# A change to a kernel

A Trainium2 kernel in Tile. Each change is traced through the code before it is run; then its result is given, and at the end why.

## The kernel

This version passes the check below.

~~~python
import math
from contextlib import ExitStack
import concourse.bass as bass
import concourse.tile as tile
from concourse import mybir
from concourse.masks import make_identity
from concourse._compat import with_exitstack
F32 = mybir.dt.float32
AF = mybir.ActivationFunctionType
ALU = mybir.AluOpType
P = 128
EPS = 1e-5
ALPHA = 0.2
NEG = -1000000000.0
MASKED = -1e30
MIN_INIT = 3e38
@with_exitstack
def kernel_body(
    ctx: ExitStack,
    tc: tile.TileContext,
    x: bass.AP,
    xt: bass.AP,
    adj: bass.AP,
    w: bass.AP,
    wt: bass.AP,
    a: bass.AP,
    wqt: bass.AP,
    wkt: bass.AP,
    wvt: bass.AP,
    wot: bass.AP,
    bq: bass.AP,
    bk: bass.AP,
    bv: bass.AP,
    bo: bass.AP,
    out: bass.AP,
):
    nc = tc.nc
    B, N, F = x.shape
    F1 = w.shape[1]
    H = 8
    D = F // H
    NB = N // P
    FC = F // P
    OC = F1 // P
    NP = H // 2
    SCALE = 1.0 / math.sqrt(D)
    assert math.frexp(SCALE)[0] == 0.5 and D == 64
    const = ctx.enter_context(tc.tile_pool(name="const", bufs=1))
    io = ctx.enter_context(tc.tile_pool(name="io", bufs=1))
    act = ctx.enter_context(tc.tile_pool(name="act", bufs=1))
    prob = ctx.enter_context(tc.tile_pool(name="prob", bufs=2))
    small = ctx.enter_context(tc.tile_pool(name="small", bufs=4))
    ps_s = ctx.enter_context(tc.tile_pool(name="ps_s", bufs=3, space=bass.MemoryType.PSUM))
    ps_t = ctx.enter_context(tc.tile_pool(name="ps_t", bufs=2, space=bass.MemoryType.PSUM))
    ps_m = ctx.enter_context(tc.tile_pool(name="ps_m", bufs=3, space=bass.MemoryType.PSUM))
    ident = const.tile([P, P], F32, name="ident")
    make_identity(nc, ident)
    eps = const.tile([P, 1], F32, name="eps")
    nc.gpsimd.memset(eps, EPS)
    w_sb = const.tile([P, FC, F1 + 1], F32, name="w_sb")
    wn_sb = const.tile([P, FC, P], F32, name="wn_sb")
    mask0 = const.tile([P, NB, N], F32, name="mask0")
    mask1 = const.tile([P, NB, N], F32, name="mask1")
    wq_sb = const.tile([P, FC, F], F32, name="wq_sb")
    wk_sb = const.tile([P, FC, F], F32, name="wk_sb")
    wv_sb = const.tile([P, FC, F], F32, name="wv_sb")
    wo_sb = const.tile([P, FC, F], F32, name="wo_sb")
    bq_sb = const.tile([P, FC], F32, name="bq_sb")
    bk_sb = const.tile([P, FC], F32, name="bk_sb")
    bv_sb = const.tile([P, F], F32, name="bv_sb")
    bo_sb = const.tile([P, F], F32, name="bo_sb")
    def load_x(b):
        xt_sb = io.tile([P, FC, N], F32, name=f"xt_{b}", tag="xt")
        nc.sync.dma_start(xt_sb, xt[b].rearrange("(c p) n -> p c n", p=P))
        x_sb = io.tile([P, NB, F], F32, name=f"x_{b}", tag="x")
        nc.sync.dma_start(x_sb, x[b].rearrange("(c p) f -> p c f", p=P))
        return xt_sb, x_sb
    nc.sync.dma_start(w_sb[:, :, :F1], w.rearrange("(c p) o -> p c o", p=P))
    loaded = {0: load_x(0)}
    wt_sb = prob.tile([P, OC, F], F32, name="wt_sb", tag="e", bufs=1)
    nc.scalar.dma_start(wt_sb, wt.rearrange("(c p) f -> p c f", p=P))
    a_sb = const.tile([P, OC, 2], F32, name="a_sb")
    nc.scalar.dma_start(a_sb, a)
    adj_sb = act.tile([P, NB, N], adj.dtype, name="adj_sb", tag="x1t")
    nc.scalar.dma_start(adj_sb, adj.rearrange("(c p) n -> p c n", p=P))
    for c in range(NB):
        nc.vector.tensor_scalar(
            mask0[:, c, :], adj_sb[:, c, :], -1.0, -NEG, ALU.add, ALU.mult
        )
        nc.vector.tensor_scalar(
            mask1[:, c, :], adj_sb[:, c, :], 0.0, MASKED, ALU.is_equal, ALU.mult
        )
    for dst, src in ((wq_sb, wqt), (wk_sb, wkt), (wv_sb, wvt), (wo_sb, wot)):
        nc.scalar.dma_start(dst, src.rearrange("(c p) d -> p c d", p=P))
    nc.gpsimd.dma_start(bq_sb, bq)
    nc.gpsimd.dma_start(bk_sb, bk)
    nc.gpsimd.dma_start(bv_sb, bv.partition_broadcast(P))
    nc.gpsimd.dma_start(bo_sb, bo.partition_broadcast(P))
    pa = ps_m.tile([P, FC, 2], F32, name="pa", tag="m")
    for c in range(FC):
        for o in range(OC):
            nc.tensor.matmul(
                pa[:, c, :],
                wt_sb[:, o, c * P : (c + 1) * P],
                a_sb[:, o, :],
                start=(o == 0),
                stop=(o == OC - 1),
            )
    nc.vector.tensor_copy(w_sb[:, :, F1 : F1 + 1], pa[:, :, 0:1])
    for c in range(FC):
        nc.vector.tensor_copy(wn_sb[:, c, :], pa[:, c, 1:2].to_broadcast([P, P]))
    def matmul_f(ps, lhs, rhs):
        for c in range(FC):
            nc.tensor.matmul(ps, lhs(c), rhs(c), start=(c == 0), stop=(c == FC - 1))
    def layernorm(z, name):
        stats = small.tile([P, NB, 6], F32, name=f"stats_{name}", tag="stats")
        mv = small.tile([P, NB, 2], F32, name=f"mv_{name}", tag="mv")
        for i in range(NB):
            nc.vector.bn_stats(stats[:, i, :], z[:, i, :])
            nc.vector.bn_aggr(mv[:, i, :], stats[:, i, :])
        rstd = small.tile([P, NB], F32, name=f"rstd_{name}", tag="rstd")
        nc.scalar.activation(rstd, mv[:, :, 1], AF.Sqrt, bias=eps)
        nc.vector.reciprocal(rstd, rstd)
        for i in range(NB):
            nc.vector.tensor_scalar(
                z[:, i, :],
                z[:, i, :],
                mv[:, i, 0:1],
                rstd[:, i : i + 1],
                ALU.subtract,
                ALU.mult,
            )
    def exp_rows(p, scores, mask, total, name):
        least = small.tile([P, 1], F32, name=f"least_{name}", tag="least")
        nc.vector.tensor_tensor_reduce(
            out=p,
            in0=scores,
            in1=mask,
            scale=-1.0,
            scalar=MIN_INIT,
            op0=ALU.add,
            op1=ALU.min,
            accum_out=least,
        )
        nc.scalar.activation(p, p, AF.Exp, bias=least, scale=-1.0, accum_out=total)
    def transpose_rows(dst, src, c, name, engine):
        pt = ps_t.tile([P, NB * P], F32, name=f"pt_{name}", tag="t")
        for i in range(NB):
            nc.tensor.transpose(
                pt[:, i * P : (i + 1) * P], src[:, i, c * P : (c + 1) * P], ident
            )
        if engine == "act":
            nc.scalar.copy(dst, pt)
        else:
            nc.vector.tensor_copy(dst, pt)
    st = {}
    def layer0_scores(b):
        xt_sb, x_sb = loaded[b]
        h_sb = act.tile([P, NB, F1 + 1], F32, name=f"h_{b}", tag="h")
        z = act.tile([P, NB, F], F32, name=f"x1_{b}", tag="x1")
        for i in range(NB):
            ph = ps_m.tile([P, F1 + 1], F32, name=f"ph_{b}_{i}", tag="m")
            matmul_f(
                ph, lambda c: xt_sb[:, c, i * P : (i + 1) * P], lambda c: w_sb[:, c, :]
            )
            nc.scalar.copy(h_sb[:, i, :], ph)
            nc.gpsimd.tensor_tensor(
                z[:, i, F1:], x_sb[:, i, F1:], h_sb[:, i, :F1], ALU.add
            )
        pn = ps_m.tile([P, N], F32, name=f"pn_{b}", tag="m")
        matmul_f(pn, lambda c: wn_sb[:, c, :], lambda c: xt_sb[:, c, :])
        e = prob.tile([P, NB, N], F32, name=f"e_{b}", tag="e", bufs=1)
        total = small.tile([P, NB], F32, name=f"tot0_{b}", tag="total", bufs=6)
        for i in range(NB):
            ei = e[:, i, :]
            nc.scalar.activation(ei, pn, AF.Identity, bias=h_sb[:, i, F1 : F1 + 1])
            nc.vector.scalar_tensor_tensor(ei, ei, ALPHA, ei, ALU.mult, ALU.max)
        for i in range(NB):
            exp_rows(e[:, i, :], e[:, i, :], mask0[:, i, :], total[:, i : i + 1], f"0_{b}_{i}")
        nc.vector.reciprocal(total, total)
        st["l0", b] = h_sb, z, e, total
    def layer0_values(b):
        x_sb = loaded.pop(b)[1]
        h_sb, z, e, total = st.pop(("l0", b))
        et = prob.tile([P, NB, N], F32, name=f"et_{b}", tag="pt")
        for j in range(NB):
            transpose_rows(et[:, j, :], e, j, f"e_{b}_{j}", "act" if j % 2 else "dve")
        for i in range(NB):
            po = ps_m.tile([P, F1], F32, name=f"po_{b}_{i}", tag="m")
            for j in range(NB):
                nc.tensor.matmul(
                    po,
                    et[:, j, i * P : (i + 1) * P],
                    h_sb[:, j, :F1],
                    start=(j == 0),
                    stop=(j == NB - 1),
                )
            nc.vector.scalar_tensor_tensor(
                z[:, i, :F1], po, total[:, i : i + 1], x_sb[:, i, :F1], ALU.mult, ALU.add
            )
        layernorm(z, f"0_{b}")
        if b + 1 < B:
            loaded[b + 1] = load_x(b + 1)
        res = act.tile([P, NB, F], F32, name=f"res_{b}", tag="res", bufs=2)
        for i in range(NB):
            nc.gpsimd.tensor_tensor(res[:, i, :], z[:, i, :], bo_sb, ALU.add)
        st["x1", b] = z
        st["res", b] = res
    def transpose_x1(b):
        z = st.pop(("x1", b))
        x1t = act.tile([P, FC, N], F32, name=f"x1t_{b}", tag="x1t")
        for c in range(FC):
            transpose_rows(x1t[:, c, :], z, c, f"x1_{b}_{c}", "act" if c % 2 else "dve")
        st["x1t", b] = x1t
    def project_qk(b, hp):
        x1t = st["x1t", b]
        cols = slice(hp * P, (hp + 1) * P)
        for what, w_t, bias in (("q", wq_sb, bq_sb), ("k", wk_sb, bk_sb)):
            ps = ps_m.tile([P, N], F32, name=f"p{what}_{b}_{hp}", tag="m")
            matmul_f(ps, lambda c: w_t[:, c, cols], lambda c: x1t[:, c, :])
            t = act.tile([P, N], F32, name=f"{what}_{b}_{hp}", tag=what, bufs=3)
            if what == "q":
                nc.vector.tensor_scalar(
                    t, ps, bias[:, hp : hp + 1], SCALE, ALU.add, ALU.mult
                )
            else:
                nc.scalar.activation(t, ps, AF.Identity, bias=bias[:, hp : hp + 1])
            st[what, b, hp] = t
    def project_v(b):
        x1t = st["x1t", b]
        v = act.tile([P, NB, F], F32, name=f"v_{b}", tag="v", bufs=2)
        for i in range(NB):
            ps = ps_m.tile([P, F], F32, name=f"pv_{b}_{i}", tag="m")
            matmul_f(
                ps, lambda c: x1t[:, c, i * P : (i + 1) * P], lambda c: wv_sb[:, c, :]
            )
            nc.vector.tensor_tensor(v[:, i, :], ps, bv_sb, ALU.add)
        st["v", b] = v
    def head_scores(b, hp):
        q, k = st.pop(("q", b, hp)), st.pop(("k", b, hp))
        heads = []
        for j in range(2):
            p = prob.tile([P, NB, N], F32, name=f"p_{b}_{hp}_{j}", tag="p", bufs=4)
            total = small.tile([P, NB], F32, name=f"tot_{b}_{hp}_{j}", tag="total", bufs=6)
            heads.append((p, total))
        for i in range(NB):
            for j, (p, total) in enumerate(heads):
                rows = slice(j * D, (j + 1) * D)
                ps = ps_s.tile([P, N], F32, name=f"ps_{b}_{hp}_{i}_{j}", tag="s")
                nc.tensor.matmul(
                    ps, q[rows, i * P : (i + 1) * P], k[rows, :], start=True, stop=True
                )
                exp_rows(
                    p[:, i, :], ps, mask1[:, i, :], total[:, i : i + 1], f"{b}_{hp}_{i}_{j}"
                )
        for p, total in heads:
            nc.vector.reciprocal(total, total)
            for i in range(NB):
                nc.vector.tensor_scalar(
                    p[:, i, :], p[:, i, :], total[:, i : i + 1], None, ALU.mult
                )
        st["p", b, hp] = [p for p, _ in heads]
    def head_values(b, hp):
        v = st["v", b]
        if hp == 0:
            st["ot", b] = act.tile([P, NP, N], F32, name=f"ot_{b}", tag="ot")
        pts = []
        for j, p in enumerate(st.pop(("p", b, hp))):
            pt = prob.tile([P, NB, N], F32, name=f"pt_{b}_{hp}_{j}", tag="pt")
            for c in range(NB):
                transpose_rows(
                    pt[:, c, :], p, c, f"p_{b}_{hp}_{j}_{c}", "act" if c % 2 else "dve"
                )
            pts.append(pt)
        po = ps_m.tile([P, N], F32, name=f"pav_{b}_{hp}", tag="m")
        for j, pt in enumerate(pts):
            head = 2 * hp + j
            for c in range(NB):
                nc.tensor.matmul(
                    po[j * D : (j + 1) * D, :],
                    v[:, c, head * D : (head + 1) * D],
                    pt[:, c, :],
                    start=(c == 0),
                    stop=(c == NB - 1),
                )
        nc.scalar.copy(st["ot", b][:, hp, :], po)
    def finish(b):
        ot, res = st.pop(("ot", b)), st.pop(("res", b))
        for i in range(NB):
            ps = ps_m.tile([P, F], F32, name=f"pf_{b}_{i}", tag="m")
            matmul_f(
                ps, lambda c: ot[:, c, i * P : (i + 1) * P], lambda c: wo_sb[:, c, :]
            )
            nc.vector.tensor_tensor(res[:, i, :], ps, res[:, i, :], ALU.add)
        layernorm(res, f"1_{b}")
        nc.sync.dma_start(out[b].rearrange("(c p) f -> p c f", p=P), res)
    layer0_scores(0)
    layer0_values(0)
    transpose_x1(0)
    project_v(0)
    project_qk(0, 0)
    before = None
    for b in range(B):
        more = b + 1 < B
        for hp in range(NP):
            head_scores(b, hp)
            if hp + 1 < NP:
                project_qk(b, hp + 1)
            if before is not None:
                head_values(*before)
            before = (b, hp)
            if hp == 0 and b > 0:
                finish(b - 1)
            if more:
                if hp == 0:
                    layer0_scores(b + 1)
                elif hp == 1:
                    layer0_values(b + 1)
                elif hp == 2:
                    transpose_x1(b + 1)
                else:
                    project_v(b + 1)
                    project_qk(b + 1, 0)
    head_values(*before)
    finish(B - 1)
def kernel(
    x,
    adj,
    L0_gnn_W,
    L0_gnn_a,
    L1_gnn_Wq,
    L1_gnn_bq,
    L1_gnn_Wk,
    L1_gnn_bk,
    L1_gnn_Wv,
    L1_gnn_bv,
    L1_gnn_Wo,
    L1_gnn_bo,
):
    import numpy as np
    import concourse.bacc as bacc
    from concourse.bass_utils import run_bass_kernel_spmd
    x, adj, W, a, Wq, bq, Wk, bk, Wv, bv, Wo, bo = (
        np.asarray(v)
        for v in (
            x, adj, L0_gnn_W, L0_gnn_a, L1_gnn_Wq, L1_gnn_bq, L1_gnn_Wk, L1_gnn_bk,
            L1_gnn_Wv, L1_gnn_bv, L1_gnn_Wo, L1_gnn_bo,
        )
    )
    laid_out = {
        "x": x,
        "xt": x.transpose(0, 2, 1),
        "adj": adj,
        "w": W,
        "wt": W.T,
        "a": a.reshape(2, -1, P).transpose(2, 1, 0),
        "wqt": Wq.T,
        "wkt": Wk.T,
        "wvt": Wv.T,
        "wot": Wo.T,
        "bq": bq.reshape(-1, P).T,
        "bk": bk.reshape(-1, P).T,
        "bv": bv,
        "bo": bo,
    }
    nc = bacc.Bacc("TRN2", target_bir_lowering=False, num_devices=1)
    arrays, args = {}, []
    for name, v in laid_out.items():
        v = np.ascontiguousarray(v)
        arrays[f"in_{name}_dram"] = v
        args.append(
            nc.dram_tensor(
                f"in_{name}_dram", v.shape, mybir.dt.from_np(v.dtype), kind="ExternalInput"
            ).ap()
        )
    args.append(nc.dram_tensor("out_0_dram", x.shape, F32, kind="ExternalOutput").ap())
    with tile.TileContext(nc) as tc:
        kernel_body(tc, *args)
    r = run_bass_kernel_spmd(nc, [arrays], core_ids=[0])
    return r.results[0]["out_0_dram"]
~~~

## The check

Each version is built for the chip and then run in the instruction-level simulator with its race detector on. The run must end, and the outputs must be finite and agree with the reference within bounds. A version can fail by a data race, a semaphore race, a deadlock, NaN or inf, wrong values, a read of memory that it has not written, or a refusal by the build. The simulator fills memory that was never written with NaN and refuses most reads of bytes that still belong to an earlier tile. Tile gives a tile its slot at its first write; tiles of one tag take their slots in the order in which the code first writes them, while other ready work may be reordered; a deadlock over slots is found when the kernel is built.

## Change 1, to the kernel above

~~~diff
--- before.py
+++ after.py
@@ -6,9 +6,11 @@
 from concourse.masks import make_identity
 from concourse._compat import with_exitstack
 F32 = mybir.dt.float32
+BF16 = mybir.dt.bfloat16
 AF = mybir.ActivationFunctionType
 ALU = mybir.AluOpType
 P = 128
+G = 32
 EPS = 1e-5
 ALPHA = 0.2
 NEG = -1000000000.0
@@ -50,24 +52,24 @@
     act = ctx.enter_context(tc.tile_pool(name="act", bufs=1))
     prob = ctx.enter_context(tc.tile_pool(name="prob", bufs=2))
     small = ctx.enter_context(tc.tile_pool(name="small", bufs=4))
-    ps_s = ctx.enter_context(tc.tile_pool(name="ps_s", bufs=3, space=bass.MemoryType.PSUM))
-    ps_t = ctx.enter_context(tc.tile_pool(name="ps_t", bufs=2, space=bass.MemoryType.PSUM))
-    ps_m = ctx.enter_context(tc.tile_pool(name="ps_m", bufs=3, space=bass.MemoryType.PSUM))
+    ps_s = ctx.enter_context(tc.tile_pool(name="ps_s", bufs=4, space=bass.MemoryType.PSUM))
+    ps_m = ctx.enter_context(tc.tile_pool(name="ps_m", bufs=4, space=bass.MemoryType.PSUM))
+    ctx.enter_context(tc.manual_schedule(engines={mybir.EngineType.PE}))
     ident = const.tile([P, P], F32, name="ident")
     make_identity(nc, ident)
     eps = const.tile([P, 1], F32, name="eps")
     nc.gpsimd.memset(eps, EPS)
-    w_sb = const.tile([P, FC, F1 + 1], F32, name="w_sb")
-    wn_sb = const.tile([P, FC, P], F32, name="wn_sb")
+    w_sb = const.tile([P, FC, F1 + 2], F32, name="w_sb")
     mask0 = const.tile([P, NB, N], F32, name="mask0")
-    mask1 = const.tile([P, NB, N], F32, name="mask1")
+    mask1 = const.tile([P, NB, N], BF16, name="mask1")
     wq_sb = const.tile([P, FC, F], F32, name="wq_sb")
     wk_sb = const.tile([P, FC, F], F32, name="wk_sb")
     wv_sb = const.tile([P, FC, F], F32, name="wv_sb")
     wo_sb = const.tile([P, FC, F], F32, name="wo_sb")
     bq_sb = const.tile([P, FC], F32, name="bq_sb")
+    bqs_sb = const.tile([P, FC], F32, name="bqs_sb")
     bk_sb = const.tile([P, FC], F32, name="bk_sb")
-    bv_sb = const.tile([P, F], F32, name="bv_sb")
+    bv_sb = const.tile([P, FC], F32, name="bv_sb")
     bo_sb = const.tile([P, F], F32, name="bo_sb")
     def load_x(b):
         xt_sb = io.tile([P, FC, N], F32, name=f"xt_{b}", tag="xt")
@@ -77,11 +79,11 @@
         return xt_sb, x_sb
     nc.sync.dma_start(w_sb[:, :, :F1], w.rearrange("(c p) o -> p c o", p=P))
     loaded = {0: load_x(0)}
-    wt_sb = prob.tile([P, OC, F], F32, name="wt_sb", tag="e", bufs=1)
+    wt_sb = prob.tile([P, OC, F], F32, name="wt_sb", tag="t", bufs=3)
     nc.scalar.dma_start(wt_sb, wt.rearrange("(c p) f -> p c f", p=P))
     a_sb = const.tile([P, OC, 2], F32, name="a_sb")
     nc.scalar.dma_start(a_sb, a)
-    adj_sb = act.tile([P, NB, N], adj.dtype, name="adj_sb", tag="x1t")
+    adj_sb = prob.tile([P, NB, N], adj.dtype, name="adj_sb", tag="t", bufs=3)
     nc.scalar.dma_start(adj_sb, adj.rearrange("(c p) n -> p c n", p=P))
     for c in range(NB):
         nc.vector.tensor_scalar(
@@ -90,12 +92,14 @@
         nc.vector.tensor_scalar(
             mask1[:, c, :], adj_sb[:, c, :], 0.0, MASKED, ALU.is_equal, ALU.mult
         )
-    for dst, src in ((wq_sb, wqt), (wk_sb, wkt), (wv_sb, wvt), (wo_sb, wot)):
+    for dst, src in ((wv_sb, wvt), (wq_sb, wqt), (wk_sb, wkt), (wo_sb, wot)):
         nc.scalar.dma_start(dst, src.rearrange("(c p) d -> p c d", p=P))
     nc.gpsimd.dma_start(bq_sb, bq)
     nc.gpsimd.dma_start(bk_sb, bk)
-    nc.gpsimd.dma_start(bv_sb, bv.partition_broadcast(P))
+    with nc.allow_non_contiguous_dma(reason="512 numbers, once"):
+        nc.gpsimd.dma_start(bv_sb, bv.rearrange("(c p) -> p c", p=P))
     nc.gpsimd.dma_start(bo_sb, bo.partition_broadcast(P))
+    nc.vector.tensor_scalar(bqs_sb, bq_sb, SCALE, None, ALU.mult)
     pa = ps_m.tile([P, FC, 2], F32, name="pa", tag="m")
     for c in range(FC):
         for o in range(OC):
@@ -106,12 +110,12 @@
                 start=(o == 0),
                 stop=(o == OC - 1),
             )
-    nc.vector.tensor_copy(w_sb[:, :, F1 : F1 + 1], pa[:, :, 0:1])
-    for c in range(FC):
-        nc.vector.tensor_copy(wn_sb[:, c, :], pa[:, c, 1:2].to_broadcast([P, P]))
+    nc.vector.tensor_copy(w_sb[:, :, F1 : F1 + 2], pa)
     def matmul_f(ps, lhs, rhs):
         for c in range(FC):
             nc.tensor.matmul(ps, lhs(c), rhs(c), start=(c == 0), stop=(c == FC - 1))
+    def psum(name):
+        return ps_m.tile([P, N], F32, name=name, tag="m")
     def layernorm(z, name):
         stats = small.tile([P, NB, 6], F32, name=f"stats_{name}", tag="stats")
         mv = small.tile([P, NB, 2], F32, name=f"mv_{name}", tag="mv")
@@ -131,7 +135,7 @@
                 ALU.mult,
             )
     def exp_rows(p, scores, mask, total, name):
-        least = small.tile([P, 1], F32, name=f"least_{name}", tag="least")
+        least = small.tile([P, 1], F32, name=f"least_{name}", tag="least", bufs=8)
         nc.vector.tensor_tensor_reduce(
             out=p,
             in0=scores,
@@ -143,186 +147,247 @@
             accum_out=least,
         )
         nc.scalar.activation(p, p, AF.Exp, bias=least, scale=-1.0, accum_out=total)
-    def transpose_rows(dst, src, c, name, engine):
-        pt = ps_t.tile([P, NB * P], F32, name=f"pt_{name}", tag="t")
-        for i in range(NB):
+    def blocks_tile(name):
+        return prob.tile([P, 4, FC, NB, G], F32, name=name, tag="t", bufs=3)
+    def transpose_blocks(t, i, src):
+        nc.vector.transpose(
+            t[:, :, :, i, :].rearrange("p r c q -> p c r q"),
+            src.rearrange("p (c r k) -> p c r k", r=4, k=G),
+        )
+    def move_blocks(dst, t, ordered):
+        for g in range(4):
+            for r in range(4):
+                part, src = slice(r * G, (r + 1) * G), t[g * G : (g + 1) * G, r]
+                if ordered:
+                    nc.sync.dma_start(
+                        dst[part].rearrange("p c (i g q) -> p (c i) g q", g=4, q=G)[:, :, g],
+                        src.rearrange("p c i q -> p (c i) q"),
+                    )
+                else:
+                    nc.sync.dma_start(
+                        dst[part, :, g * P : (g + 1) * P],
+                        src.rearrange("p c i q -> p c (i q)"),
+                    )
+    def turned(pool, name, **kw):
+        return pool.tile([P, FC, N], F32, name=name, **kw)
+    st = {}
+    def l0_project(b, i):
+        xt_sb, x_sb = loaded[b]
+        if i == 0:
+            st["h", b] = act.tile([P, NB, F1 + 2], F32, name=f"h_{b}", tag="h")
+            st["x1", b] = act.tile([P, NB, F], F32, name=f"x1_{b}", tag="x1", bufs=2)
+        h_sb, z = st["h", b], st["x1", b]
+        ph = ps_m.tile([P, F1 + 2], F32, name=f"ph_{b}_{i}", tag="m")
+        matmul_f(ph, lambda c: xt_sb[:, c, i * P : (i + 1) * P], lambda c: w_sb[:, c, :])
+        nc.scalar.copy(h_sb[:, i, :], ph)
+        nc.gpsimd.tensor_tensor(z[:, i, F1:], x_sb[:, i, F1:], h_sb[:, i, :F1], ALU.add)
+    def l0_scores(b):
+        h_sb = st["h", b]
+        pn = psum(f"pn_{b}")
+        for j in range(NB):
             nc.tensor.transpose(
-                pt[:, i * P : (i + 1) * P], src[:, i, c * P : (c + 1) * P], ident
-            )
-        if engine == "act":
-            nc.scalar.copy(dst, pt)
-        else:
-            nc.vector.tensor_copy(dst, pt)
-    st = {}
-    def layer0_scores(b):
-        xt_sb, x_sb = loaded[b]
-        h_sb = act.tile([P, NB, F1 + 1], F32, name=f"h_{b}", tag="h")
-        z = act.tile([P, NB, F], F32, name=f"x1_{b}", tag="x1")
-        for i in range(NB):
-            ph = ps_m.tile([P, F1 + 1], F32, name=f"ph_{b}_{i}", tag="m")
-            matmul_f(
-                ph, lambda c: xt_sb[:, c, i * P : (i + 1) * P], lambda c: w_sb[:, c, :]
-            )
-            nc.scalar.copy(h_sb[:, i, :], ph)
-            nc.gpsimd.tensor_tensor(
-                z[:, i, F1:], x_sb[:, i, F1:], h_sb[:, i, :F1], ALU.add
-            )
-        pn = ps_m.tile([P, N], F32, name=f"pn_{b}", tag="m")
-        matmul_f(pn, lambda c: wn_sb[:, c, :], lambda c: xt_sb[:, c, :])
-        e = prob.tile([P, NB, N], F32, name=f"e_{b}", tag="e", bufs=1)
-        total = small.tile([P, NB], F32, name=f"tot0_{b}", tag="total", bufs=6)
-        for i in range(NB):
-            ei = e[:, i, :]
-            nc.scalar.activation(ei, pn, AF.Identity, bias=h_sb[:, i, F1 : F1 + 1])
-            nc.vector.scalar_tensor_tensor(ei, ei, ALPHA, ei, ALU.mult, ALU.max)
-        for i in range(NB):
-            exp_rows(e[:, i, :], e[:, i, :], mask0[:, i, :], total[:, i : i + 1], f"0_{b}_{i}")
+                pn[:, j * P : (j + 1) * P],
+                h_sb[:, j, F1 + 1 : F1 + 2].to_broadcast([P, P]),
+                ident,
+            )
+        total = small.tile([P, NB], F32, name=f"tot0_{b}", tag="total0", bufs=2)
+        t = blocks_tile(f"et_b_{b}")
+        for i0 in range(0, NB, 2):
+            e = prob.tile([P, 2, N], F32, name=f"e_{b}_{i0}", tag="p", bufs=5)
+            for i in range(i0, i0 + 2):
+                ei = e[:, i - i0, :]
+                nc.scalar.activation(
+                    ei, pn, AF.Prelu, bias=h_sb[:, i, F1 : F1 + 1], alpha=ALPHA
+                )
+                exp_rows(ei, ei, mask0[:, i, :], total[:, i : i + 1], f"0_{b}_{i}")
+                transpose_blocks(t, i, ei)
         nc.vector.reciprocal(total, total)
-        st["l0", b] = h_sb, z, e, total
-    def layer0_values(b):
-        x_sb = loaded.pop(b)[1]
-        h_sb, z, e, total = st.pop(("l0", b))
-        et = prob.tile([P, NB, N], F32, name=f"et_{b}", tag="pt")
+        et = turned(prob, f"et_{b}", tag="pt", bufs=4)
+        move_blocks(et, t, True)
+        st["l0", b] = et, total
+    def l0_values(b, i):
+        x_sb = loaded[b][1]
+        h_sb, z = st["h", b], st["x1", b]
+        et, total = st["l0", b]
+        po = ps_m.tile([P, F1], F32, name=f"po_{b}_{i}", tag="m")
         for j in range(NB):
-            transpose_rows(et[:, j, :], e, j, f"e_{b}_{j}", "act" if j % 2 else "dve")
-        for i in range(NB):
-            po = ps_m.tile([P, F1], F32, name=f"po_{b}_{i}", tag="m")
-            for j in range(NB):
-                nc.tensor.matmul(
-                    po,
-                    et[:, j, i * P : (i + 1) * P],
-                    h_sb[:, j, :F1],
-                    start=(j == 0),
-                    stop=(j == NB - 1),
-                )
-            nc.vector.scalar_tensor_tensor(
-                z[:, i, :F1], po, total[:, i : i + 1], x_sb[:, i, :F1], ALU.mult, ALU.add
-            )
+            nc.tensor.matmul(
+                po, et[:, j, i * P : (i + 1) * P], h_sb[:, j, :F1], start=(j == 0), stop=(j == NB - 1)
+            )
+        nc.vector.scalar_tensor_tensor(
+            z[:, i, :F1], po, total[:, i : i + 1], x_sb[:, i, :F1], ALU.mult, ALU.add
+        )
+        if i == NB - 1:
+            l0_end(b)
+    def l0_end(b):
+        z = st["x1", b]
+        loaded.pop(b)
         layernorm(z, f"0_{b}")
         if b + 1 < B:
             loaded[b + 1] = load_x(b + 1)
-        res = act.tile([P, NB, F], F32, name=f"res_{b}", tag="res", bufs=2)
+        t = blocks_tile(f"x1t_b_{b}")
         for i in range(NB):
-            nc.gpsimd.tensor_tensor(res[:, i, :], z[:, i, :], bo_sb, ALU.add)
-        st["x1", b] = z
-        st["res", b] = res
-    def transpose_x1(b):
-        z = st.pop(("x1", b))
-        x1t = act.tile([P, FC, N], F32, name=f"x1t_{b}", tag="x1t")
-        for c in range(FC):
-            transpose_rows(x1t[:, c, :], z, c, f"x1_{b}_{c}", "act" if c % 2 else "dve")
+            transpose_blocks(t, i, z[:, i, :])
+        x1t = turned(act, f"x1t_{b}", tag="x1t")
+        move_blocks(x1t, t, True)
         st["x1t", b] = x1t
-    def project_qk(b, hp):
+        for i in range(NB):
+            nc.gpsimd.tensor_tensor(z[:, i, :], z[:, i, :], bo_sb, ALU.add)
+    def project(b, hp, what):
         x1t = st["x1t", b]
         cols = slice(hp * P, (hp + 1) * P)
-        for what, w_t, bias in (("q", wq_sb, bq_sb), ("k", wk_sb, bk_sb)):
-            ps = ps_m.tile([P, N], F32, name=f"p{what}_{b}_{hp}", tag="m")
-            matmul_f(ps, lambda c: w_t[:, c, cols], lambda c: x1t[:, c, :])
-            t = act.tile([P, N], F32, name=f"{what}_{b}_{hp}", tag=what, bufs=3)
-            if what == "q":
-                nc.vector.tensor_scalar(
-                    t, ps, bias[:, hp : hp + 1], SCALE, ALU.add, ALU.mult
-                )
-            else:
-                nc.scalar.activation(t, ps, AF.Identity, bias=bias[:, hp : hp + 1])
-            st[what, b, hp] = t
-    def project_v(b):
+        w_t = wq_sb if what == "q" else wk_sb
+        ps = psum(f"p{what}_{b}_{hp}")
+        matmul_f(ps, lambda c: w_t[:, c, cols], lambda c: x1t[:, c, :])
+        t = act.tile([P, N], F32, name=f"{what}_{b}_{hp}", tag=what, bufs=2)
+        if what == "q":
+            nc.scalar.activation(
+                t, ps, AF.Identity, bias=bqs_sb[:, hp : hp + 1], scale=SCALE
+            )
+        else:
+            nc.scalar.activation(t, ps, AF.Identity, bias=bk_sb[:, hp : hp + 1])
+        st[what, b, hp] = t
+    def project_v(b, i):
         x1t = st["x1t", b]
-        v = act.tile([P, NB, F], F32, name=f"v_{b}", tag="v", bufs=2)
-        for i in range(NB):
-            ps = ps_m.tile([P, F], F32, name=f"pv_{b}_{i}", tag="m")
-            matmul_f(
-                ps, lambda c: x1t[:, c, i * P : (i + 1) * P], lambda c: wv_sb[:, c, :]
-            )
-            nc.vector.tensor_tensor(v[:, i, :], ps, bv_sb, ALU.add)
-        st["v", b] = v
-    def head_scores(b, hp):
-        q, k = st.pop(("q", b, hp)), st.pop(("k", b, hp))
-        heads = []
+        v = act.tile([P, F], F32, name=f"v_{b}_{i}", tag="v", bufs=7)
+        ps = psum(f"pv_{b}_{i}")
+        matmul_f(ps, lambda c: x1t[:, c, i * P : (i + 1) * P], lambda c: wv_sb[:, c, :])
+        nc.scalar.copy(v, ps)
+        st["v", b, i] = v
+    def head_scores(b, hp, i):
+        q, k = st["q", b, hp], st["k", b, hp]
+        if i == 0:
+            st["t", b, hp] = [blocks_tile(f"t_{b}_{hp}_{j}") for j in range(2)]
+            st["tot", b, hp] = small.tile(
+                [P, NB, 2], F32, name=f"tot_{b}_{hp}", tag="total", bufs=3
+            )
+        if i % 2 == 0:
+            st["pp"] = [
+                prob.tile([P, 2, N], F32, name=f"p_{b}_{hp}_{i}_{j}", tag="p", bufs=5)
+                for j in range(2)
+            ]
+        total = st["tot", b, hp]
+        pss = []
         for j in range(2):
-            p = prob.tile([P, NB, N], F32, name=f"p_{b}_{hp}_{j}", tag="p", bufs=4)
-            total = small.tile([P, NB], F32, name=f"tot_{b}_{hp}_{j}", tag="total", bufs=6)
-            heads.append((p, total))
-        for i in range(NB):
-            for j, (p, total) in enumerate(heads):
-                rows = slice(j * D, (j + 1) * D)
-                ps = ps_s.tile([P, N], F32, name=f"ps_{b}_{hp}_{i}_{j}", tag="s")
-                nc.tensor.matmul(
-                    ps, q[rows, i * P : (i + 1) * P], k[rows, :], start=True, stop=True
-                )
-                exp_rows(
-                    p[:, i, :], ps, mask1[:, i, :], total[:, i : i + 1], f"{b}_{hp}_{i}_{j}"
-                )
-        for p, total in heads:
+            rows = slice(j * D, (j + 1) * D)
+            ps = ps_s.tile([P, N], F32, name=f"ps_{b}_{hp}_{i}_{j}", tag="s")
+            nc.tensor.matmul(
+                ps, q[rows, i * P : (i + 1) * P], k[rows, :], start=True, stop=True
+            )
+            pss.append(ps)
+        for j in range(2):
+            exp_rows(
+                st["pp"][j][:, i % 2, :],
+                pss[j],
+                mask1[:, i, :],
+                total[:, i, j : j + 1],
+                f"{b}_{hp}_{i}_{j}",
+            )
+        for j in range(2):
+            transpose_blocks(st["t", b, hp][j], i, st["pp"][j][:, i % 2, :])
+        if i == NB - 1:
             nc.vector.reciprocal(total, total)
-            for i in range(NB):
-                nc.vector.tensor_scalar(
-                    p[:, i, :], p[:, i, :], total[:, i : i + 1], None, ALU.mult
-                )
-        st["p", b, hp] = [p for p, _ in heads]
+            wide = small.tile([P, NB, 2, D], F32, name=f"wide_{b}_{hp}", tag="wide", bufs=2)
+            nc.gpsimd.tensor_copy(wide, total.unsqueeze(3).to_broadcast([P, NB, 2, D]))
+            st["wide", b, hp] = wide
+            st["pt", b, hp] = []
+            for j, t in enumerate(st.pop(("t", b, hp))):
+                pt = turned(prob, f"pt_{b}_{hp}_{j}", tag="pt", bufs=4)
+                move_blocks(pt, t, False)
+                st["pt", b, hp].append(pt)
     def head_values(b, hp):
-        v = st["v", b]
-        if hp == 0:
-            st["ot", b] = act.tile([P, NP, N], F32, name=f"ot_{b}", tag="ot")
-        pts = []
-        for j, p in enumerate(st.pop(("p", b, hp))):
-            pt = prob.tile([P, NB, N], F32, name=f"pt_{b}_{hp}_{j}", tag="pt")
-            for c in range(NB):
-                transpose_rows(
-                    pt[:, c, :], p, c, f"p_{b}_{hp}_{j}_{c}", "act" if c % 2 else "dve"
-                )
-            pts.append(pt)
-        po = ps_m.tile([P, N], F32, name=f"pav_{b}_{hp}", tag="m")
-        for j, pt in enumerate(pts):
-            head = 2 * hp + j
-            for c in range(NB):
+        pts, wide = st.pop(("pt", b, hp)), st.pop(("wide", b, hp))
+        po = psum(f"pav_{b}_{hp}")
+        for c in range(NB):
+            for j in range(2):
+                head = 2 * hp + j
                 nc.tensor.matmul(
                     po[j * D : (j + 1) * D, :],
-                    v[:, c, head * D : (head + 1) * D],
-                    pt[:, c, :],
+                    st["v", b, c][:, head * D : (head + 1) * D],
+                    pts[j][:, c, :],
                     start=(c == 0),
                     stop=(c == NB - 1),
                 )
-        nc.scalar.copy(st["ot", b][:, hp, :], po)
-    def finish(b):
-        ot, res = st.pop(("ot", b)), st.pop(("res", b))
+        pr = psum(f"pr_{b}_{hp}")
         for i in range(NB):
-            ps = ps_m.tile([P, F], F32, name=f"pf_{b}_{i}", tag="m")
-            matmul_f(
-                ps, lambda c: ot[:, c, i * P : (i + 1) * P], lambda c: wo_sb[:, c, :]
-            )
-            nc.vector.tensor_tensor(res[:, i, :], ps, res[:, i, :], ALU.add)
-        layernorm(res, f"1_{b}")
-        nc.sync.dma_start(out[b].rearrange("(c p) f -> p c f", p=P), res)
-    layer0_scores(0)
-    layer0_values(0)
-    transpose_x1(0)
-    project_v(0)
-    project_qk(0, 0)
+            nc.tensor.transpose(
+                pr[:, i * P : (i + 1) * P],
+                wide[:, i, :, :].rearrange("p j d -> p (j d)"),
+                ident,
+            )
+        ot = act.tile([P, N], F32, name=f"ot_{b}_{hp}", tag="ot", bufs=5)
+        nc.scalar.copy(
+            ot.rearrange("p (i g q) -> p i g q", i=NB, g=4),
+            po.rearrange("p (g i q) -> p i g q", g=4, i=NB),
+        )
+        nc.vector.tensor_tensor(ot, ot, pr, ALU.mult)
+        st["ot", b, hp] = ot
+    def finish(b, i):
+        z = st["x1", b]
+        ps = psum(f"pf_{b}_{i}")
+        matmul_f(
+            ps, lambda c: st["ot", b, c][:, i * P : (i + 1) * P], lambda c: wo_sb[:, c, :]
+        )
+        nc.vector.tensor_tensor(z[:, i, :], ps, z[:, i, :], ALU.add)
+        if i == NB - 1:
+            layernorm(z, f"1_{b}")
+            nc.sync.dma_start(out[b].rearrange("(c p) f -> p c f", p=P), z)
+    pb = psum("pb")
+    matmul_f(pb, lambda c: bv_sb[:, c : c + 1].to_broadcast([P, P]), lambda c: wo_sb[:, c, :])
+    nc.vector.tensor_tensor(bo_sb, pb, bo_sb, ALU.add)
+    for i in range(NB):
+        l0_project(0, i)
+    l0_scores(0)
+    for i in range(NB):
+        l0_values(0, i)
+    project(0, 0, "q")
+    project(0, 0, "k")
+    for i in range(NB - 1):
+        project_v(0, i)
     before = None
     for b in range(B):
         more = b + 1 < B
+        def qk(bb, hp):
+            project(bb, hp, "q")
+            project(bb, hp, "k")
         for hp in range(NP):
-            head_scores(b, hp)
-            if hp + 1 < NP:
-                project_qk(b, hp + 1)
+            head_scores(b, hp, 0)
+            head_scores(b, hp, 1)
+            if hp == 0:
+                project_v(b, NB - 1)
+                qk(b, 1)
+            elif hp == 1:
+                if b > 0:
+                    for i in range(NB - 1):
+                        finish(b - 1, i)
+            elif hp == 2:
+                if more:
+                    for i in range(NB):
+                        l0_values(b + 1, i)
+            elif more:
+                qk(b + 1, 0)
+            head_scores(b, hp, 2)
+            head_scores(b, hp, 3)
             if before is not None:
                 head_values(*before)
             before = (b, hp)
-            if hp == 0 and b > 0:
-                finish(b - 1)
-            if more:
-                if hp == 0:
-                    layer0_scores(b + 1)
-                elif hp == 1:
-                    layer0_values(b + 1)
-                elif hp == 2:
-                    transpose_x1(b + 1)
-                else:
-                    project_v(b + 1)
-                    project_qk(b + 1, 0)
+            if hp == 0:
+                if more:
+                    for i in range(NB):
+                        l0_project(b + 1, i)
+                    l0_scores(b + 1)
+            elif hp == 1:
+                qk(b, 2)
+            elif hp == 2:
+                if b > 0:
+                    finish(b - 1, NB - 1)
+                qk(b, 3)
+            elif more:
+                for i in range(NB - 1):
+                    project_v(b + 1, i)
     head_values(*before)
-    finish(B - 1)
+    for i in range(NB):
+        finish(B - 1, i)
 def kernel(
     x,
     adj,
~~~

### Trace

1. The diff, in order.
 - Names: adds `BF16` and `G = 32`.
 - Pools: PSUM goes from 3+2+3 banks to `ps_s` 4 + `ps_m` 4. `manual_schedule(engines={PE})` fixes the PE order.
 - Constants: `w_sb` gets F1+2 columns, `wn_sb` goes, `mask1` is bf16, `bqs_sb` is new, `bv_sb` is [P, FC].
 - Setup: `wt_sb` and `adj_sb` share tag `t` (3 slots). `pa` is copied whole.
 - Helpers: DVE 32x32 transposes into `blocks_tile`, and 16 DMAs in `move_blocks`.
 - Layer 0: split into `l0_project`, `l0_scores`, `l0_values`, `l0_end`. Tag `x1` has 2 slots, `h` 1, `p` 5, `pt` 4.
 - Layer 1: `res` goes and `z` carries the residual. `q`/`k` have 2 slots, `v` 7, `ot` 5. The 1/total scale moves after the value product, through `wide` and `pr`.
 - The main loop is interleaved anew.

2. Shapes. `z[:, i, F1:]` takes `h_sb[:, i, :F1]`, so F1 = F/2. A [P, N] fp32 PSUM tile must fit one 2 KiB bank, and a [P, F] one too; with N = F = 512, NB = FC = 4, F1 = 256, OC = 2. `bufs=7` for `v` fits NB = 4 (4 + 3). B is not printed.

3. Do the block transposes give the right index? `t[g*32+k, r, c, i, q] = src_i[g*32+q, c*128+r*32+k]`. The ordered move puts it at `dst[r*32+k, c, i*128+g*32+q]`, a true transpose. The unordered move puts it at column g*128+i*32+q, and `po.rearrange("p (g i q) -> p i g q")` undoes that before the multiply by `pr`. The 4 x 4 pairs (g, r) cover all 128 partitions. This closes.

4. Is the arithmetic kept? `scale=SCALE` with `bqs_sb = bq*SCALE` gives (ps+bq)*SCALE. Prelu with alpha 0.2 is the leaky max. Rows of normalised probabilities sum to 1, so the bias bv passes through Wo as bv·Wo, which `pb` adds to `bo_sb`. `pr[j*64+d, i*128+n]` is 1/total of head j, row n. `pn` carries column F1+1 of h across all partitions. bf16 holds -1e30 closely enough for a mask. This closes.

5. Two heads share bank `po`, with matmuls interleaved over j. Output partitions are 0-63 and 64-127, which are different quadrants. The Trainium skill's PSUM page states that the start flag clears only the bank in the quadrants written, and that groups in different quadrants are independent. This closes.

6. SBUF bytes per partition.
 - const: 512+4+4128+8192+4096+32768+2048+80 = 51828.
 - io: 16384.
 - act: h 4128, x1 16384, x1t 8192, q and k 8192, v 14336, ot 10240 = 61472.
 - prob: t 24576, p 20480, pt 32768 = 77824.
 - small: 384+128+64+32+32+96+4096 = 4832.
 The sum is 212340. Padding the small tiles to 32 bytes adds 428, giving 212768. The SBUF page of the Trainium skill gives about 208 KiB = 212992. It fits by a thin margin that leaves some doubt.

7. Tag `v`: v_1_3 is the eighth tile and needs v_0_0, last read by `head_values(0, 3)`, later on PE. Its copy waits while `pv_1_3` holds one `ps_m` bank. pq_1_1 and pk_1_1 drain through ACT, pav_0_3 takes a bank, its matmuls finish, and v_0_0 is released. This closes.

8. Tag `pt`: in hp = 1, et_{b+1} and pt_b_0 (2) hold three slots, so one of pt_b_1 waits for `head_values(b, 0)`. That call comes after `head_scores(b, 1, 3)`, whose matmuls need only `ps_s`. Tag `t`: x1t_b_{b+1} may hold one slot until `qk(b, 3)` releases x1t_b, leaving two for t_b_3. Tag `q`: q_{b+1}_0 takes the slot of q_b_2. These close.

9. Tag `ot`, 5 slots: ot_b_1 for b = 1 is the sixth tile and waits for `finish(0, 3)`, which follows `head_values(1, 1)` on PE. po and pr hold two banks, and pf needs a third. That is possible if the other two are free, so `ot` alone does not block.

10. Tag `x1`, 2 slots. The tile is first written in `l0_project` by `nc.gpsimd.tensor_tensor(z[:, i, F1:], ...)`. Its last use is now in `finish(b, 3)`, then `layernorm(z, ...)` and the output DMA. Trips by hand:
 - Before the loop: x1_0.
 - b = 0, hp = 0: x1_1. Both slots are held. At hp = 2, `l0_values(1, i)` writes x1_1, which has its slot.
 - b = 1, hp = 0: `l0_project(2, i)` wants x1_2. The slot of x1_0 is free only after `finish(0, 3)`, which sits at `elif hp == 2: if b > 0: finish(b - 1, NB - 1)`, after the scores and `head_values`. The GpSimd write waits; `ph` is drained by ACT into h_2 anyway, so PE goes on.
 - b = 1, hp = 1: `finish(0, 0..2)` adds three rows. x1_0 stays live, as row 3 and the layernorm are missing.
 - b = 1, hp = 2, middle: `l0_values(2, 0..3)` on PE.

11. Can those four calls drain? Each takes a `ps_m` tile po_2_i, and its only reader is `nc.vector.scalar_tensor_tensor(z[:, i, :F1], po, ...)` with z = x1_2, which has no slot. No other reader frees the bank. Four calls hold four tiles, and `ps_m` has `bufs=4`. PE then issues `head_scores(1, 2, 2)` and `(1, 2, 3)` into `ps_s`, and next `head_values(1, 1)` asks `psum("pav_1_1")` for a fifth `ps_m` bank.

12. Could another order avoid it? The bank comes free after x1_2 is written, x1_2 gets its slot after `finish(0, 3)`, and `finish(0, 3)` stands after `head_values(1, 1)` in the PE program. `manual_schedule(engines={PE})` keeps PE in written order, and reordering DVE, ACT or GpSimd cannot supply the missing matmuls. The cycle is closed: pav_1_1 → po_2_i → x1_2 → x1_0 → finish(0, 3) → pav_1_1. It needs b = 1 with `more` true, so B >= 3. With B = 2 it never arises. The value of B is not printed.

13. New operands: the stationary broadcast of `bv_sb` and the `to_broadcast` input of the PE transpose read SBUF with step 0 along the free dimension. Partitions come from dim 0, as required. `total.unsqueeze(3)` on GpSimd reads SBUF only. `bo_sb` is loaded before `pb` adds to it. No fault here.

14. Weighing: the values and indices close, and the space fits narrowly. The cycle over `x1` and `ps_m` holds on every schedule once three batch items exist, and it would be met while slots are assigned at build. What speaks for a pass is only a batch of one or two. The forecast is a deadlock over slots.

Verdict before the run: it deadlocks (chance of passing: 17 in 100).

### Result

The version deadlocked.

~~~text
DeadlockException: Deadlock detected!
Tile x_3_1395 (needed by I-1396, InstDMACopy from kernel.py::78) is waiting for a slot of tag 'x' of pool 'io' (bufs=1); all of that tag's slots are held by x_2_709.
Tile x1_2_1106 (needed by I-1113, InstTensorTensor from kernel.py::183) is waiting for a slot of tag 'x1' of pool 'act' (bufs=2); all of that tag's slots are held by x1_0_142, x1_1_438.
Tile pav_1_1_1486 (needed by I-1487, InstMatmult from kernel.py::304) is waiting for a slot of tag 'm' of pool 'ps_m' (bufs=4); all of that tag's slots are held by po_2_0_1352, po_2_1_1358, po_2_2_1364, po_2_3_1370.
Tile xt_4_2103 (needed by I-2104, InstDMACopy from kernel.py::76) is waiting for a slot of tag 'xt' of pool 'io' (bufs=1); all of that tag's slots are held by xt_3_1393.
If the tiles on a line above must be live at the same time, raise bufs= for their tag or give some of them another tag.
  line 442, in kernel: with tile.TileContext(nc) as tc:
~~~

## Trying a fix

Steps 10 to 12 found this cycle: pav_1_1 waits on po_2_0 to po_2_3, their readers on x1_2, and x1_2 on x1_0, held for finish(0, 3). The repair issues that last row beside the other three, before the l0_values calls.

~~~diff
--- before.py
+++ after.py
@@ -359,5 +359,5 @@
             elif hp == 1:
                 if b > 0:
-                    for i in range(NB - 1):
+                    for i in range(NB):
                         finish(b - 1, i)
             elif hp == 2:
@@ -380,6 +380,4 @@
                 qk(b, 2)
             elif hp == 2:
-                if b > 0:
-                    finish(b - 1, NB - 1)
                 qk(b, 3)
             elif more:
~~~

All four ot tiles of the earlier batch are written by hp 0, so the four finish calls can run at hp 1 and release x1_0 before po_2_0 is issued. No tile or byte is added, and ot tiles come free sooner. Each pf bank drains into x1_0, which already has its slot. What remains is a fault that the deadlock hid: a wrong value from the block transposes or a later wait over t and pt. A pass is likelier. Chance of passing: 81 in 100.

The patched version stopped with an error in the simulator.

~~~text
NotImplementedError: the simulator doesn't model ACTIVATE function Prelu
~~~

### A second try, on top of the first

The first cause stood: the version now builds, no deadlock over slots is reported, and a second fault that the deadlock hid shows. The message says that the simulator does not model the ACTIVATE function `Prelu`. The change brought it in at one printed place, in `l0_scores`, where `AF.Prelu` with `alpha=ALPHA` replaced an `AF.Identity` activation and a `scalar_tensor_tensor`. Every batch passes through it, so no run can end. A repair has to supply max(ALPHA * y, y), with y = pn + bias, from functions that the check runs. The kernel that passes forms it with exactly those two instructions, over the same operands, so that pair is put back inside the new loop over `e`. `Identity`, `Exp` and `Sqrt`, the other printed functions, all stood in the passing kernel.

~~~diff
--- before.py
+++ after.py
@@ -197,7 +197,6 @@
             for i in range(i0, i0 + 2):
                 ei = e[:, i - i0, :]
-                nc.scalar.activation(
-                    ei, pn, AF.Prelu, bias=h_sb[:, i, F1 : F1 + 1], alpha=ALPHA
-                )
+                nc.scalar.activation(ei, pn, AF.Identity, bias=h_sb[:, i, F1 : F1 + 1])
+                nc.vector.scalar_tensor_tensor(ei, ei, ALPHA, ei, ALU.mult, ALU.max)
                 exp_rows(ei, ei, mask0[:, i, :], total[:, i : i + 1], f"0_{b}_{i}")
                 transpose_blocks(t, i, ei)
~~~

Both instructions ran in the passing kernel, the second in place on `ei`, and give the leaky maximum for ALPHA = 0.2. `pn` is still drained by ScalarE alone, and no tile, slot or byte is added, so the freed cycle should stay open. The risk lies in what has not yet run to its end: the 32x32 transposes over four-dimensional patterns, the 16 moves per tile, the broadcast operands on TensorE and the two interleaved groups in one bank. Steps 3 to 5 close on them. Chance of passing: 80 in 100.

The patched version passed the check.

The run confirms both patches together, though not on a chip. The first patch, which moves `finish(b - 1, 3)`, cures the cycle. It gives up finishing row 3 a trip later; by the same reasoning a place just before `l0_values` at hp = 2 would also break the cycle, though that was not run. The first forecast named a wrong value or a later wait as what remained; what came was the unmodelled `Prelu`. The second patch gives up `Prelu` for one more VectorE instruction per row block. It forms the same function and only quiets the check, answering the simulator's limit and no fault of the kernel's logic. The last forecast says "Steps 3 to 5 close on them"; the broadcast operands belong to step 13.

## Why change 1 failed

A tile gets its slot at its first write, as the stated check says, and only after the old holder's last use. So where `manual_schedule` fixes the PE order, the release must not need PE work written behind a PE instruction that can itself go on only after that release. A tile that waits does no harm while PE can still reach the work that frees its slot, as in steps 7 to 9. Before the change `z` ended at the transposes and the GpSimd add that writes `res`, and `finish(b - 1)` at hp = 0 stood ahead of `layer0_values(b + 1)` at hp = 1. The second rule comes from the simulator's message: a function that it does not model ends the run, however right the arithmetic.

On a chip. The build stops while the instructions are being ordered, so no program exists and nothing reaches a chip.

The trace in hindsight. The forecast of a deadlock was right, and steps 10 to 12 decided it. The sum of step 6 recounts to 212340, and 212768 with padding; no space refusal came, and the patched version leaves the sum unchanged. Step 2 took N = F = 512 as a supposition; `H = 8` with the assert `D == 64` fixes F, and the four po tiles fit NB = 4. Step 12 rested on B, which is left out; tile xt_4 shows at least five batch items, settling the one doubt that spoke for a pass. The waits of x_3 and xt_4 were not traced; they are likely followers, since x_2 is still to be read by the writes of x1_2, and xt_3 by PE work behind the stop. Step 4 is right on the arithmetic of Prelu but did not ask whether the simulator models it. That fault was hidden until the deadlock was gone. The pass of the patched version bears out the closings of steps 3 to 5, 7, 8 and 13 for this check, with Prelu replaced by the earlier pair. It does not test step 9, since the moved `finish(0, 3)` now stands ahead of `head_values(1, 1)`.

To carry over. When a change makes a tile live longer and fixes the PE order, find the PE instruction whose result releases the oldest slot. Then count the PSUM tiles issued before it whose only reader writes the new tile. If they fill their tag and PE needs one more tile of it before that instruction, the order is a deadlock. A deadlock at build hides whatever the simulator would refuse, so check each function that the change brings in as well.
